# Row layout made partition-major, with set-up, support split, marking halves and block-sum pipeline rearranged across engines

A Trainium2 kernel in raw Bass, reviewed for correctness before it was run.

## The reference

~~~python
import numpy as np
import jax
import jax.numpy as jnp
def _softmax(x, axis=-1):
    return jax.nn.softmax(x, axis=axis)
def _gelu(x):
    return jax.nn.gelu(x, approximate=True)
def _silu(x):
    return jax.nn.silu(x)
def _sigmoid(x):
    return jax.nn.sigmoid(x)
def _layernorm(x, axis=-1, eps=1e-05):
    m = jnp.mean(x, axis=axis, keepdims=True)
    v = jnp.var(x, axis=axis, keepdims=True)
    return (x - m) / jnp.sqrt(v + eps)
def _scatter_add(tgt, idx, src, axis=0):
    return tgt.at[idx].add(src)
def _segment_sum(src, seg, n):
    return jax.ops.segment_sum(src, seg, n)
kernel_name = 'mk_adj_resnorm_d1_adj_r2_58db30'
def setup_inputs(seed: int=0):
    np.random.seed(seed)
    _w = jnp.asarray
    def _rec_inputs():
        import jax
        import jax.numpy as jnp
        _gk = jax.random.key(seed)
        x = -9.806e-05 + 1 * jax.random.normal(jax.random.fold_in(_gk, 1), (4096, 64), jnp.float32)
        _w = (1.0 + jnp.arange(4096, dtype=jnp.float32)) ** (-0.5)
        _w = _w / _w.mean()
        _pij = jnp.clip(0.00390625 * _w[:, None] * _w[None, :], 0.0, 1.0)
        _a = jax.random.uniform(jax.random.fold_in(_gk, 2), (4096, 4096)) < _pij
        _af = _a.astype(jnp.float32)
        adj = _af
        return (x, adj)
    x, adj = _rec_inputs()
    def _L0_gnn_setup():
        import jax, jax.numpy as jnp
        import numpy as np
        N, D_IN, D_OUT = (4096, 64, 64)
        MAX_NEIGH = 100
        DECAY = 0.5
        key = jax.random.key(seed)
        k1, k2, k3, k4 = jax.random.split(key, 4)
        stdv = 1.0 / np.sqrt(D_OUT)
        inputs = {'input': jax.random.normal(k1, (N, D_IN), dtype=jnp.float32), 'adj': jax.random.randint(k2, (N, N), 0, 2).astype(jnp.float32), 'weight': jax.random.uniform(k3, (D_IN, D_OUT), minval=-stdv, maxval=stdv, dtype=jnp.float32), 'bias': jax.random.uniform(k4, (D_OUT,), minval=-stdv, maxval=stdv, dtype=jnp.float32)}
        return inputs
    _L0_gnn_all = _L0_gnn_setup()
    _L0_gnn_in = {k: v for k, v in _L0_gnn_all.items() if k in ('weight', 'bias')}
    del _L0_gnn_all
    return {'x': x, 'adj': adj, 'L0_gnn_weight': _L0_gnn_in['weight'], 'L0_gnn_bias': _L0_gnn_in['bias']}
def reference(x, adj, L0_gnn_weight, L0_gnn_bias):
    import jax
    import jax.numpy as jnp
    def _L0_gnn_ref(input, adj, weight, bias):
        import jax, jax.numpy as jnp
        import numpy as np
        N, D_IN, D_OUT = (4096, 64, 64)
        MAX_NEIGH = 100
        DECAY = 0.5
        support = input @ weight
        mask = (adj != 0).astype(support.dtype)
        rank = jnp.cumsum(mask, axis=1)
        deg = rank[:, -1:]
        k = jnp.minimum(deg, float(MAX_NEIGH))
        pos = rank - (deg - k)
        w = mask * jnp.where(pos > 0, DECAY ** (k - pos), 0.0)
        out = w @ support + bias
        return out
    x = _layernorm(x + _L0_gnn_ref(x, adj, L0_gnn_weight, L0_gnn_bias), axis=-1)
    return x
_drawn_inputs = setup_inputs
def setup_inputs(seed=0):
    import zlib
    import numpy as np
    out = dict(_drawn_inputs(seed))
    spreads = {}
    factors = {}
    for name, (base, spread) in spreads.items():
        noise = np.random.default_rng([zlib.crc32(name.encode()), seed]).standard_normal(out[name].shape)
        drawn = base * np.exp(spread * noise) if base else spread * noise
        out[name] = jnp.asarray(drawn.astype(out[name].dtype))
    for name, factor in factors.items():
        out[name] = (out[name] * factor).astype(out[name].dtype)
    return out
~~~

## The kernel before

This version passed the check below.

~~~python
import concourse.bass as bass
from concourse import mybir
from contextlib import ExitStack
def gnn_decay_resnorm_kernel(nc: bass.Bass, x: bass.AP, adj: bass.AP, weight: bass.AP, bias: bass.AP, out: bass.AP):
    fp32, bf16, i16 = mybir.dt.float32, mybir.dt.bfloat16, mybir.dt.int16
    ALU = mybir.AluOpType
    ACT = mybir.ActivationFunctionType
    AX = mybir.AxisListType
    P = 128
    N, D = x.shape
    MAX_NEIGH = 100
    EPS = 1e-5
    LSB = 128
    REAL, CARRY, ONES = P - 2, P - 2, P - 1
    NB = -(-N // REAL)
    PAD = NB * REAL
    TILES = N // P
    U = 4
    GROUPS = TILES // U
    CHUNK = [7, 7, 7, 6, 6]
    CH0 = [0, 7, 14, 21, 27]
    K = len(CHUNK)
    CW = max(CHUNK) * P
    BY_DVE = (1, 3)
    RING = 4
    LAG = 3
    ABOVE = -LSB
    TAG = 2 ** 14
    SELF = TAG - LSB
    SCALE = 2.0 ** (127 - MAX_NEIGH)
    ONE0 = LSB * (MAX_NEIGH + 1) - TAG - (ABOVE * (REAL - 1) + SELF + ABOVE)
    assert sum(CHUNK) == NB and ONE0 == -28 * LSB
    x_rows = x.rearrange("(t p) d -> p t d", p=P)
    out_rows = out.rearrange("(t p) d -> p t d", p=P)
    ctx = ExitStack()
    with ctx:
        def sb(name, shape, dt):
            return ctx.enter_context(nc.sbuf_tensor(name, shape, dt))
        def pb(name, shape, dt):
            return ctx.enter_context(nc.psum_tensor(name, shape, dt))
        def sem(name):
            return ctx.enter_context(nc.semaphore(name))
        adj_sb = [sb(f"adj_sb{u}", [P, PAD], fp32) for u in range(U)]
        marks = [sb(f"marks{u}", [P, NB, P], bf16) for u in range(U)]
        marksT = [sb(f"marksT{n}", [P, CW], bf16) for n in range(RING)]
        weights = [sb(f"weights{n}", [P, CW], i16) for n in range(RING)]
        h64 = sb("h64", [P, NB, 64], bf16)
        h32 = sb("h32", [P, NB, 32], bf16)
        h16 = sb("h16", [P, NB, 16], bf16)
        h8 = sb("h8", [P, NB, 8], bf16)
        block_sum = sb("block_sum", [P, NB], fp32)
        c128 = sb("c128", [P, NB - 1], fp32)
        x_sb = sb("x_sb", [P, TILES, D], fp32)
        xT = sb("xT", [D, PAD], fp32)
        w_sb = sb("w_sb", [D, D], fp32)
        bias_sb = sb("bias_sb", [P, D], fp32)
        xb = sb("xb", [P, TILES, D], fp32)
        support = sb("support", [P, NB, D], fp32)
        rest = sb("rest", [P, NB, D], fp32)
        parts = sb("parts", [P, NB, 3, D], bf16)
        ident_f = sb("ident_f", [P, P], fp32)
        ident = sb("ident", [P, P], bf16)
        rule_f = sb("rule_f", [P, P], fp32)
        rule = sb("rule", [P, P], bf16)
        z = sb("z", [P, U, D], fp32)
        zx = sb("zx", [P, U, D], fp32)
        stats = sb("stats", [P, U, 6], fp32)
        mv = sb("mv", [P, U, 2], fp32)
        veps = sb("veps", [P, U], fp32)
        rstd = sb("rstd", [P, U], fp32)
        mhalf = sb("mhalf", [P, U], fp32)
        eps = sb("eps", [P, U], fp32)
        zeros = sb("zeros", [P, NB], fp32)
        ones = sb("ones", [P, NB], fp32)
        y = sb("y", [P, 2, U, D], fp32)
        tr_ps = [pb(f"tr_ps{n}", [P, 1024], bf16) for n in range(2)]
        bits_ps = pb("bits_ps", [P, 2, 1024], fp32)
        sum_ps = [pb(f"sum_ps{n}", [P, 512], fp32) for n in range(2)]
        flat_ps = bits_ps[:, :, :].rearrange("p a b -> p (a b)")
        sums = [sum_ps[n][:, 0:3 * D] for n in range(2)]
        adj_in = [sem(f"adj_in{u}") for u in range(U)]
        x_in, w_in, bias_in = sem("x_in"), sem("w_in"), sem("bias_in")
        out_done = [sem(f"out_done{n}") for n in range(2)]
        pool_step = sem("pool_step")
        consts = sem("consts")
        support_T = sem("support_T")
        xT_done = sem("xT_done")
        support_out = sem("support_out")
        split = sem("split")
        reset = sem("reset")
        masked = sem("masked")
        halved = sem("halved")
        carried = sem("carried")
        transposed = sem("transposed")
        marksT_act, marksT_dve = sem("marksT_act"), sem("marksT_dve")
        counted = sem("counted")
        weighed = sem("weighed")
        multiplied = sem("multiplied")
        summed = sem("summed")
        added = sem("added")
        bn1, bn2 = sem("bn1"), sem("bn2")
        norm = sem("norm")
        HSTEPS, NSTEPS = 5, 4
        block = ctx.enter_context(nc.Block())
        def act_copies(k):
            return len([n for n in range(k) if n not in BY_DVE])
        def dve_copies(k):
            return k - act_copies(k)
        def wait_marksT(eng, g, u, k):
            t = g * U + u
            if k in BY_DVE:
                eng.wait_ge(marksT_dve, t * dve_copies(K) + dve_copies(k + 1))
            else:
                eng.wait_ge(marksT_act, t * act_copies(K) + act_copies(k + 1))
        def back(g, u, k, lag):
            s = u * K + k - lag
            return g + s // (U * K), s // K % U, s % K
        @block.sync
        def _(sp):
            def load(g, u, first):
                if not first:
                    sp.wait_ge(masked, 2 * ((g - 1) * U + u + 1))
                sp.dma_start(adj_sb[u][:, 0:N], adj[bass.ds((g * U + u) * P, P), :]).then_inc(adj_in[u], 16)
            def store(g, half):
                sp.wait_ge(norm, NSTEPS * (g + 1))
                sp.dma_start(out_rows[:, bass.ds(g * U, U), :], y[:, half]).then_inc(out_done[half], 16)
            sp.dma_start(x_sb[:], x_rows).then_inc(x_in, 16)
            sp.dma_start(w_sb[:], weight).then_inc(w_in, 16)
            sp.dma_start(bias_sb[:], bias.rearrange("(o d) -> o d", o=1).broadcast_to([P, D])).then_inc(bias_in, 16)
            for u in range(U):
                load(0, u, True)
            for u in range(U):
                load(1, u, False)
            with sp.Fori(1, GROUPS // 2) as h:
                for i in range(2):
                    for u in range(U):
                        load(h * 2 + i, u, False)
                    store(h * 2 + i - 2, i)
            for i in range(2):
                store(GROUPS - 2 + i, i)
            for i in range(2):
                sp.wait_ge(out_done[i], 16 * GROUPS // 2)
        @block.gpsimd
        def _(pool):
            gp = nc.gpsimd
            n_step = [0]
            def step(ins):
                n_step[0] += 1
                ins.then_inc(pool_step, 1)
            def wait_steps():
                pool.wait_ge(pool_step, n_step[0])
            step(gp.memset(ident_f[:], 0.0))
            step(gp.iota(rule_f[:], pattern=[[-LSB, P]], base=ONE0, channel_multiplier=0,
                         allow_small_or_imprecise_dtypes=True))
            step(gp.memset(xT[:, N:PAD], 0.0))
            wait_steps()
            step(gp.affine_select(out=ident_f[:], in_=ident_f[:], compare_op=ALU.not_equal, fill=1.0, base=0,
                                  pattern=[[-1, P]], channel_multiplier=1))
            step(gp.affine_select(out=rule_f[:], in_=rule_f[:], compare_op=ALU.is_ge, fill=float(ABOVE), base=-ONES,
                                  pattern=[[0, P]], channel_multiplier=1))
            wait_steps()
            step(gp.affine_select(out=rule_f[:], in_=rule_f[:], compare_op=ALU.is_gt, fill=0.0, base=0,
                                  pattern=[[-1, P]], channel_multiplier=1))
            step(gp.tensor_copy(ident[:], ident_f[:]))
            wait_steps()
            step(gp.affine_select(out=rule_f[:], in_=rule_f[:], compare_op=ALU.not_equal, fill=float(SELF), base=0,
                                  pattern=[[-1, P]], channel_multiplier=1))
            wait_steps()
            step(gp.memset(rule_f[:, REAL:P], 0.0))
            wait_steps()
            gp.tensor_copy(rule[:], rule_f[:]).then_inc(consts, 1)
            for u in range(U):
                gp.memset(adj_sb[u][:, N:PAD], 0.0).then_inc(consts, 1)
                gp.memset(marks[u][:, :, CARRY:P], 1.0).then_inc(consts, 1)
            gp.memset(c128[:], float(P)).then_inc(consts, 1)
            gp.memset(parts[:], 0.0).then_inc(consts, 1)
            step(gp.memset(mhalf[:], -0.5))
            step(gp.memset(eps[:], EPS))
            step(gp.memset(zeros[:], 0.0))
            step(gp.memset(ones[:], 1.0))
            pool.wait_ge(consts, 2 * U + 3)
            R = REAL
            pool.wait_ge(support_out, 2)
            gp.tensor_copy(parts[0:R, :, 0, :], support[0:R]).then_inc(split, 1)
            pool.wait_ge(split, 1)
            gp.tensor_tensor(rest[0:R], support[0:R], parts[0:R, :, 0, :], ALU.subtract).then_inc(split, 1)
            pool.wait_ge(split, 2)
            gp.tensor_copy(parts[0:R, :, 1, :], rest[0:R]).then_inc(split, 1)
            pool.wait_ge(split, 3)
            gp.tensor_tensor(rest[0:R], rest[0:R], parts[0:R, :, 1, :], ALU.subtract).then_inc(split, 1)
            pool.wait_ge(split, 4)
            gp.tensor_copy(parts[0:R, :, 2, :], rest[0:R]).then_inc(split, 1)
            pool.wait_ge(x_in, 16)
            pool.wait_ge(bias_in, 16)
            step(gp.tensor_tensor(xb[:], x_sb[:], bias_sb[:, None, :].broadcast_to([P, TILES, D]), ALU.add))
            wait_steps()
            def normalise(g, half, stored):
                pool.wait_ge(summed, U * (g + 1))
                gp.tensor_tensor(zx[:], z[:], xb[:, bass.ds(g * U, U), :], ALU.add).then_inc(added, 1)
                pool.wait_ge(bn2, U * (g + 1))
                gp.tensor_tensor(veps[:], mv[:, :, 1], eps[:], ALU.add).then_inc(norm, 1)
                pool.wait_ge(norm, NSTEPS * g + 1)
                gp.tensor_tensor(rstd[:], veps[:], mhalf[:], ALU.pow).then_inc(norm, 1)
                if stored is not None:
                    pool.wait_ge(out_done[half], 16 * stored)
                gp.tensor_tensor(y[:, half], zx[:], mv[:, :, 0:1].broadcast_to([P, U, D]),
                                 ALU.subtract).then_inc(norm, 1)
                pool.wait_ge(norm, NSTEPS * g + 3)
                gp.tensor_tensor(y[:, half], y[:, half], rstd[:, :, None].broadcast_to([P, U, D]),
                                 ALU.mult).then_inc(norm, 1)
            def reset_carries(g):
                for u in range(U):
                    pool.wait_ge(transposed, K * (g * U + u + 1))
                    gp.tensor_tensor(marks[u][:, :, CARRY], zeros[:], ones[:], ALU.add).then_inc(reset, 1)
            reset_carries(0)
            normalise(0, 0, None)
            reset_carries(1)
            normalise(1, 1, None)
            with pool.Fori(1, GROUPS // 2) as h:
                for i in range(2):
                    reset_carries(h * 2 + i)
                    normalise(h * 2 + i, i, h)
        @block.tensor
        def _(pe):
            mm = nc.tensor.matmul
            pe.wait_ge(consts, 2 * U + 3)
            pe.wait_ge(x_in, 16)
            for h in range(2):
                if h:
                    pe.wait_ge(xT_done, h)
                for n in range(TILES // 2):
                    last = nc.tensor.transpose(flat_ps[0:D, n * P:(n + 1) * P], x_sb[:, h * TILES // 2 + n, :],
                                               ident_f[:])
                last.then_inc(support_T, 1)
            pe.wait_ge(w_in, 16)
            pe.wait_ge(xT_done, 2)
            for b in range(NB):
                dst = flat_ps[0:REAL, b * D:(b + 1) * D] if b < NB - 1 else sum_ps[0][0:REAL, 0:D]
                last = mm(dst, xT[:, b * REAL:(b + 1) * REAL], w_sb[:], start=True, stop=True)
            last.then_inc(support_T, 1)
            def transposes(g, u, k, first):
                if k == 0:
                    pe.wait_ge(carried, g * U + u + 1)
                s = u * K + k
                if s >= 2 or not first:
                    wait_marksT(pe, *back(g, u, k, 2))
                for n in range(CHUNK[k]):
                    last = nc.tensor.transpose(tr_ps[s % 2][:, n * P:(n + 1) * P],
                                               marks[u][:, CH0[k] + n, :], ident[:])
                last.then_inc(transposed, 1)
            def count(g, u, k, first):
                s = u * K + k
                wait_marksT(pe, g, u, k)
                if s >= 2 or not first:
                    pe.wait_ge(weighed, g * (U * K) + s - 1)
                else:
                    pe.wait_ge(support_out, 2)
                for c in range(0, CHUNK[k] * P, 512):
                    e = min(c + 512, CHUNK[k] * P)
                    last = mm(bits_ps[:, s % 2, c:e], rule[:], marksT[s % RING][:, c:e], start=True, stop=True)
                last.then_inc(counted, 1)
            def product(g, u, k, first):
                s = u * K + k
                pe.wait_ge(weighed, g * (U * K) + s + 1)
                if k == 0:
                    if u >= 2 or not first:
                        pe.wait_ge(summed, g * U + u - 1)
                    elif u == 0:
                        pe.wait_ge(split, 5)
                w = weights[s % RING][:].bitcast(bf16)
                for n in range(CHUNK[k]):
                    b = CH0[k] + n
                    last = mm(sums[u % 2], w[:, n * P:(n + 1) * P], parts[:, b].rearrange("p a d -> p (a d)"),
                              start=(b == 0), stop=(b == NB - 1))
                last.then_inc(multiplied, 1)
            def group(g, first):
                for u in range(U):
                    for k in range(K):
                        s = u * K + k
                        transposes(g, u, k, first)
                        for fn, lag in ((count, 1), (product, LAG)):
                            if s >= lag or not first:
                                fn(*back(g, u, k, lag), first and s >= lag)
            group(0, True)
            with pe.Fori(1, GROUPS) as g:
                group(g, False)
            for d in range(LAG):
                if d < 1:
                    count(GROUPS - 1, U - 1, K - 1, False)
                product(*back(GROUPS - 1, U - 1, K - 1, LAG - 1 - d), False)
        @block.scalar
        def _(act):
            H = N // 2
            for h in range(2):
                act.wait_ge(support_T, h + 1)
                nc.scalar.copy(xT[:, h * H:(h + 1) * H], flat_ps[0:D, 0:H]).then_inc(xT_done, 1)
            act.wait_ge(support_T, 3)
            nc.scalar.mul(support[0:REAL, 0:NB - 1, :].rearrange("p b d -> p (b d)"),
                          flat_ps[0:REAL, 0:(NB - 1) * D], SCALE).then_inc(support_out, 1)
            nc.scalar.mul(support[0:REAL, NB - 1, :], sum_ps[0][0:REAL, 0:D], SCALE).then_inc(support_out, 1)
            def copy_marks(g, u, k, first):
                s = u * K + k
                act.wait_ge(transposed, g * (U * K) + s + 1)
                if s >= RING or not first:
                    act.wait_ge(counted, g * (U * K) + s + 1 - RING)
                c = CHUNK[k] * P
                nc.scalar.copy(marksT[s % RING][:, 0:c].bitcast(fp32),
                               tr_ps[s % 2][:, 0:c].bitcast(fp32)).then_inc(marksT_act, 1)
            def weigh(g, u, k, first):
                s = u * K + k
                act.wait_ge(counted, g * (U * K) + s + 1)
                if s >= RING or not first:
                    act.wait_ge(multiplied, g * (U * K) + s + 1 - RING)
                c = CHUNK[k] * P
                nc.scalar.activation(weights[s % RING][:, 0:c], bits_ps[:, s % 2, 0:c],
                                     ACT.Relu).then_inc(weighed, 1)
            def group(g, first):
                for u in range(U):
                    for k in range(K):
                        if k not in BY_DVE:
                            copy_marks(g, u, k, first)
                        s = u * K + k
                        if s >= 1 or not first:
                            weigh(*back(g, u, k, 1), first and s >= 1)
            group(0, True)
            with act.Fori(1, GROUPS) as g:
                group(g, False)
            weigh(GROUPS - 1, U - 1, K - 1, False)
        @block.vector
        def _(dve):
            v = nc.vector
            HALF = NB // 2 + 1
            def mark(g, u, part, first):
                lo, hi = (0, HALF) if part == 0 else (HALF, NB)
                if part == 0:
                    dve.wait_ge(adj_in[u], 16 * (g + 1))
                    if not first:
                        dve.wait_ge(reset, (g - 1) * U + u + 1)
                v.tensor_scalar(marks[u][:, lo:hi, 0:REAL],
                                adj_sb[u][:, lo * REAL:hi * REAL].rearrange("p (b c) -> p b c", c=REAL),
                                0.0, 1.0, ALU.not_equal, ALU.add).then_inc(masked, 1)
            def block_sums(g, u, steps):
                t = g * U + u
                src = [marks[u], h64, h32, h16]
                dst = [h64, h32, h16, h8]
                for n in steps:
                    if n == 0:
                        dve.wait_ge(masked, 2 * t + 2)
                    else:
                        dve.wait_ge(halved, HSTEPS * t + n)
                    if n < 4:
                        w = 64 >> n
                        v.tensor_tensor(dst[n][:, :, :], src[n][:, :, 0:w], src[n][:, :, w:2 * w],
                                        ALU.add).then_inc(halved, 1)
                    elif n == 4:
                        v.tensor_reduce(block_sum[:], h8[:, :, :], AX.X, ALU.add).then_inc(halved, 1)
                    else:
                        v.tensor_tensor_scan(marks[u][:, NB - 2::-1, CARRY], block_sum[:, NB - 1:0:-1], c128[:],
                                             1.0, ALU.add, ALU.subtract).then_inc(carried, 1)
            def copy_marks(g, u, k, first):
                s = u * K + k
                dve.wait_ge(transposed, g * (U * K) + s + 1)
                if s >= RING or not first:
                    dve.wait_ge(counted, g * (U * K) + s + 1 - RING)
                c = CHUNK[k] * P
                v.tensor_copy(marksT[s % RING][:, 0:c].bitcast(fp32),
                              tr_ps[s % 2][:, 0:c].bitcast(fp32)).then_inc(marksT_dve, 1)
            def add_parts(g, u, first):
                dve.wait_ge(multiplied, K * (g * U + u + 1))
                if u == 0 and not first:
                    dve.wait_ge(added, g)
                v.tensor_reduce(z[:, u, :], sums[u % 2].rearrange("p (a d) -> p d a", a=3), AX.X,
                                ALU.add).then_inc(summed, 1)
            def statistics(g):
                dve.wait_ge(added, g + 1)
                for u in range(U):
                    v.bn_stats(stats[:, u, :], zx[:, u, :]).then_inc(bn1, 1)
            def wait_statistics(g):
                dve.wait_ge(bn1, U * (g + 1))
            def aggregate():
                for u in range(U):
                    v.bn_aggr(mv[:, u, :], stats[:, u, :]).then_inc(bn2, 1)
            def tile(g, u, first):
                tile0 = first and u == 0
                if u == 3 and not first:
                    wait_statistics(g - 1)
                mark(g, u, 0, first)
                if u == 3 and not first:
                    aggregate()
                if not tile0:
                    g1, u1 = (g, u - 1) if u else (g - 1, U - 1)
                    copy_marks(g1, u1, 1, first)
                mark(g, u, 1, first)
                block_sums(g, u, (0,))
                if not tile0:
                    copy_marks(g1, u1, 3, first)
                block_sums(g, u, (1, 2, 3, 4, 5))
                if not (first and u < 2):
                    add_parts(*((g, u - 2, first) if u >= 2 else (g - 1, u + 2, False)))
                if u == 2 and not first:
                    statistics(g - 1)
            dve.wait_ge(consts, 2 * U + 3)
            for u in range(U):
                tile(0, u, True)
            with dve.Fori(1, GROUPS) as g:
                for u in range(U):
                    tile(g, u, False)
            G = GROUPS - 1
            copy_marks(G, U - 1, 1, False)
            add_parts(G, U - 2, False)
            copy_marks(G, U - 1, 3, False)
            add_parts(G, U - 1, False)
            statistics(G)
            wait_statistics(G)
            aggregate()
_INS = ['x', 'adj', 'L0_gnn_weight', 'L0_gnn_bias']
_OUTS = [((4096, 64), 'float32')]
def kernel(**inputs):
    import numpy as _np
    import concourse.bacc as _bacc
    from concourse import mybir as _mybir
    from concourse.bass_utils import run_bass_kernel_spmd as _run
    nc = _bacc.Bacc("TRN2", target_bir_lowering=False, num_devices=1)
    arrays, args = {}, []
    for name in _INS:
        a = _np.ascontiguousarray(inputs[name])
        arrays[f"in_{name}_dram"] = a
        args.append(nc.dram_tensor(f"in_{name}_dram", a.shape, _mybir.dt.from_np(a.dtype), kind="ExternalInput").ap())
    for i, (shape, dtype) in enumerate(_OUTS):
        dt = _mybir.dt.from_np(_np.dtype(dtype))
        args.append(nc.dram_tensor(f"out_{i}_dram", shape, dt, kind="ExternalOutput").ap())
    gnn_decay_resnorm_kernel(nc, *args)
    r = _run(nc, [arrays], core_ids=[0])
    return r.results[0]["out_0_dram"]
~~~

## The change

The rewrite shortens the prologue and takes load off the Vector engine's steady loop. Rows of `x`, `adj` and `out` are assigned as `(p t)` so each partition owns contiguous rows, and the transposed `x` is scattered back to natural column order through `xT_strided`. Transposing, support and the three-way bf16 split now run in halves or quarters shared by TensorE, ScalarE and VectorE. In the loop, a padded even block count suits the fast Vector modes, one halving level is dropped, the block sum and carry of a tile run beside the next tile's marking, and VectorE keeps only one of the five `marksT` copies.

~~~diff
--- before.py
+++ after.py
@@ -12,27 +12,32 @@
     EPS = 1e-5
     LSB = 128
     REAL, CARRY, ONES = P - 2, P - 2, P - 1
     NB = -(-N // REAL)
-    PAD = NB * REAL
+    NBE = NB + NB % 2
+    PAD = NBE * REAL
     TILES = N // P
     U = 4
     GROUPS = TILES // U
     CHUNK = [7, 7, 7, 6, 6]
     CH0 = [0, 7, 14, 21, 27]
     K = len(CHUNK)
     CW = max(CHUNK) * P
-    BY_DVE = (1, 3)
+    BY_DVE = (2,)
     RING = 4
     LAG = 3
     ABOVE = -LSB
     TAG = 2 ** 14
     SELF = TAG - LSB
     SCALE = 2.0 ** (127 - MAX_NEIGH)
     ONE0 = LSB * (MAX_NEIGH + 1) - TAG - (ABOVE * (REAL - 1) + SELF + ABOVE)
     assert sum(CHUNK) == NB and ONE0 == -28 * LSB
-    x_rows = x.rearrange("(t p) d -> p t d", p=P)
-    out_rows = out.rearrange("(t p) d -> p t d", p=P)
+    x_rows = x.rearrange("(p t) d -> p t d", p=P)
+    out_rows = out.rearrange("(p t) d -> p t d", p=P)
+    adj_rows = adj.rearrange("(p t) j -> p t j", p=P)
+    QUARTER = TILES // 4
+    HB = (NB - 1) // 2
+    HALVES = [(0, HB), (HB, NB)]
     ctx = ExitStack()
     with ctx:
         def sb(name, shape, dt):
             return ctx.enter_context(nc.sbuf_tensor(name, shape, dt))
@@ -40,15 +45,14 @@
             return ctx.enter_context(nc.psum_tensor(name, shape, dt))
         def sem(name):
             return ctx.enter_context(nc.semaphore(name))
         adj_sb = [sb(f"adj_sb{u}", [P, PAD], fp32) for u in range(U)]
-        marks = [sb(f"marks{u}", [P, NB, P], bf16) for u in range(U)]
+        marks = [sb(f"marks{u}", [P, NBE, P], bf16) for u in range(U)]
         marksT = [sb(f"marksT{n}", [P, CW], bf16) for n in range(RING)]
         weights = [sb(f"weights{n}", [P, CW], i16) for n in range(RING)]
         h64 = sb("h64", [P, NB, 64], bf16)
         h32 = sb("h32", [P, NB, 32], bf16)
         h16 = sb("h16", [P, NB, 16], bf16)
-        h8 = sb("h8", [P, NB, 8], bf16)
         block_sum = sb("block_sum", [P, NB], fp32)
         c128 = sb("c128", [P, NB - 1], fp32)
         x_sb = sb("x_sb", [P, TILES, D], fp32)
         xT = sb("xT", [D, PAD], fp32)
@@ -75,17 +79,21 @@
         y = sb("y", [P, 2, U, D], fp32)
         tr_ps = [pb(f"tr_ps{n}", [P, 1024], bf16) for n in range(2)]
         bits_ps = pb("bits_ps", [P, 2, 1024], fp32)
         sum_ps = [pb(f"sum_ps{n}", [P, 512], fp32) for n in range(2)]
-        flat_ps = bits_ps[:, :, :].rearrange("p a b -> p (a b)")
+        half_ps = bits_ps[:, :, :].rearrange("p a (b d) -> p a b d", d=D)
+        xT_strided = xT[:, 0:N].rearrange("d (p t) -> d t p", t=TILES)
         sums = [sum_ps[n][:, 0:3 * D] for n in range(2)]
         adj_in = [sem(f"adj_in{u}") for u in range(U)]
         x_in, w_in, bias_in = sem("x_in"), sem("w_in"), sem("bias_in")
         out_done = [sem(f"out_done{n}") for n in range(2)]
         pool_step = sem("pool_step")
+        ident_done = sem("ident_done")
         consts = sem("consts")
-        support_T = sem("support_T")
-        xT_done = sem("xT_done")
+        parts_zero = sem("parts_zero")
+        x_turned = sem("x_turned")
+        xT_act, xT_dve = sem("xT_act"), sem("xT_dve")
+        supported = sem("supported")
         support_out = sem("support_out")
         split = sem("split")
         reset = sem("reset")
         masked = sem("masked")
@@ -99,10 +107,11 @@
         summed = sem("summed")
         added = sem("added")
         bn1, bn2 = sem("bn1"), sem("bn2")
         norm = sem("norm")
-        HSTEPS, NSTEPS = 5, 4
+        HSTEPS, NSTEPS, SPLITS = 4, 4, 5
         block = ctx.enter_context(nc.Block())
+        CONSTS = 2 * U + 3
         def act_copies(k):
             return len([n for n in range(k) if n not in BY_DVE])
         def dve_copies(k):
             return k - act_copies(k)
@@ -119,17 +128,17 @@
         def _(sp):
             def load(g, u, first):
                 if not first:
                     sp.wait_ge(masked, 2 * ((g - 1) * U + u + 1))
-                sp.dma_start(adj_sb[u][:, 0:N], adj[bass.ds((g * U + u) * P, P), :]).then_inc(adj_in[u], 16)
+                sp.dma_start(adj_sb[u][:, None, 0:N], adj_rows[:, bass.ds(g * U + u, 1), :]).then_inc(adj_in[u], 16)
             def store(g, half):
                 sp.wait_ge(norm, NSTEPS * (g + 1))
                 sp.dma_start(out_rows[:, bass.ds(g * U, U), :], y[:, half]).then_inc(out_done[half], 16)
             sp.dma_start(x_sb[:], x_rows).then_inc(x_in, 16)
             sp.dma_start(w_sb[:], weight).then_inc(w_in, 16)
-            sp.dma_start(bias_sb[:], bias.rearrange("(o d) -> o d", o=1).broadcast_to([P, D])).then_inc(bias_in, 16)
             for u in range(U):
                 load(0, u, True)
+            sp.dma_start(bias_sb[:], bias.rearrange("(o d) -> o d", o=1).broadcast_to([P, D])).then_inc(bias_in, 16)
             for u in range(U):
                 load(1, u, False)
             with sp.Fori(1, GROUPS // 2) as h:
                 for i in range(2):
@@ -151,46 +160,34 @@
                 pool.wait_ge(pool_step, n_step[0])
             step(gp.memset(ident_f[:], 0.0))
             step(gp.iota(rule_f[:], pattern=[[-LSB, P]], base=ONE0, channel_multiplier=0,
                          allow_small_or_imprecise_dtypes=True))
-            step(gp.memset(xT[:, N:PAD], 0.0))
-            wait_steps()
-            step(gp.affine_select(out=ident_f[:], in_=ident_f[:], compare_op=ALU.not_equal, fill=1.0, base=0,
-                                  pattern=[[-1, P]], channel_multiplier=1))
+            wait_steps()
+            gp.affine_select(out=ident_f[:], in_=ident_f[:], compare_op=ALU.not_equal, fill=1.0, base=0,
+                             pattern=[[-1, P]], channel_multiplier=1).then_inc(ident_done, 1)
             step(gp.affine_select(out=rule_f[:], in_=rule_f[:], compare_op=ALU.is_ge, fill=float(ABOVE), base=-ONES,
                                   pattern=[[0, P]], channel_multiplier=1))
-            wait_steps()
-            step(gp.affine_select(out=rule_f[:], in_=rule_f[:], compare_op=ALU.is_gt, fill=0.0, base=0,
-                                  pattern=[[-1, P]], channel_multiplier=1))
-            step(gp.tensor_copy(ident[:], ident_f[:]))
-            wait_steps()
-            step(gp.affine_select(out=rule_f[:], in_=rule_f[:], compare_op=ALU.not_equal, fill=float(SELF), base=0,
-                                  pattern=[[-1, P]], channel_multiplier=1))
-            wait_steps()
-            step(gp.memset(rule_f[:, REAL:P], 0.0))
-            wait_steps()
-            gp.tensor_copy(rule[:], rule_f[:]).then_inc(consts, 1)
+            gp.memset(xT[:, N:PAD], 0.0).then_inc(consts, 1)
             for u in range(U):
                 gp.memset(adj_sb[u][:, N:PAD], 0.0).then_inc(consts, 1)
                 gp.memset(marks[u][:, :, CARRY:P], 1.0).then_inc(consts, 1)
             gp.memset(c128[:], float(P)).then_inc(consts, 1)
-            gp.memset(parts[:], 0.0).then_inc(consts, 1)
+            pool.wait_ge(ident_done, 1)
+            gp.tensor_copy(ident[:], ident_f[:]).then_inc(ident_done, 1)
+            wait_steps()
+            step(gp.affine_select(out=rule_f[:], in_=rule_f[:], compare_op=ALU.is_gt, fill=0.0, base=0,
+                                  pattern=[[-1, P]], channel_multiplier=1))
+            wait_steps()
+            step(gp.affine_select(out=rule_f[:], in_=rule_f[:], compare_op=ALU.not_equal, fill=float(SELF), base=0,
+                                  pattern=[[-1, P]], channel_multiplier=1))
+            wait_steps()
+            step(gp.memset(rule_f[:, REAL:P], 0.0))
+            wait_steps()
+            gp.tensor_copy(rule[:], rule_f[:]).then_inc(consts, 1)
             step(gp.memset(mhalf[:], -0.5))
             step(gp.memset(eps[:], EPS))
             step(gp.memset(zeros[:], 0.0))
             step(gp.memset(ones[:], 1.0))
-            pool.wait_ge(consts, 2 * U + 3)
-            R = REAL
-            pool.wait_ge(support_out, 2)
-            gp.tensor_copy(parts[0:R, :, 0, :], support[0:R]).then_inc(split, 1)
-            pool.wait_ge(split, 1)
-            gp.tensor_tensor(rest[0:R], support[0:R], parts[0:R, :, 0, :], ALU.subtract).then_inc(split, 1)
-            pool.wait_ge(split, 2)
-            gp.tensor_copy(parts[0:R, :, 1, :], rest[0:R]).then_inc(split, 1)
-            pool.wait_ge(split, 3)
-            gp.tensor_tensor(rest[0:R], rest[0:R], parts[0:R, :, 1, :], ALU.subtract).then_inc(split, 1)
-            pool.wait_ge(split, 4)
-            gp.tensor_copy(parts[0:R, :, 2, :], rest[0:R]).then_inc(split, 1)
             pool.wait_ge(x_in, 16)
             pool.wait_ge(bias_in, 16)
             step(gp.tensor_tensor(xb[:], x_sb[:], bias_sb[:, None, :].broadcast_to([P, TILES, D]), ALU.add))
             wait_steps()
@@ -210,9 +207,9 @@
                                  ALU.mult).then_inc(norm, 1)
             def reset_carries(g):
                 for u in range(U):
                     pool.wait_ge(transposed, K * (g * U + u + 1))
-                    gp.tensor_tensor(marks[u][:, :, CARRY], zeros[:], ones[:], ALU.add).then_inc(reset, 1)
+                    gp.tensor_tensor(marks[u][:, 0:NB, CARRY], zeros[:], ones[:], ALU.add).then_inc(reset, 1)
             reset_carries(0)
             normalise(0, 0, None)
             reset_carries(1)
             normalise(1, 1, None)
@@ -222,23 +219,28 @@
                     normalise(h * 2 + i, i, h)
         @block.tensor
         def _(pe):
             mm = nc.tensor.matmul
-            pe.wait_ge(consts, 2 * U + 3)
+            pe.wait_ge(ident_done, 1)
             pe.wait_ge(x_in, 16)
-            for h in range(2):
-                if h:
-                    pe.wait_ge(xT_done, h)
-                for n in range(TILES // 2):
-                    last = nc.tensor.transpose(flat_ps[0:D, n * P:(n + 1) * P], x_sb[:, h * TILES // 2 + n, :],
+            for q in range(4):
+                if q >= 2:
+                    pe.wait_ge(xT_act if q == 2 else xT_dve, 1)
+                for n in range(QUARTER):
+                    last = nc.tensor.transpose(bits_ps[0:D, q % 2, n * P:(n + 1) * P], x_sb[:, q * QUARTER + n, :],
                                                ident_f[:])
-                last.then_inc(support_T, 1)
+                last.then_inc(x_turned, 1)
             pe.wait_ge(w_in, 16)
-            pe.wait_ge(xT_done, 2)
-            for b in range(NB):
-                dst = flat_ps[0:REAL, b * D:(b + 1) * D] if b < NB - 1 else sum_ps[0][0:REAL, 0:D]
-                last = mm(dst, xT[:, b * REAL:(b + 1) * REAL], w_sb[:], start=True, stop=True)
-            last.then_inc(support_T, 1)
+            pe.wait_ge(xT_act, 2)
+            pe.wait_ge(xT_dve, 2)
+            pe.wait_ge(consts, 1)
+            for h, (lo, hi) in enumerate(HALVES):
+                for b in range(lo, hi):
+                    dst = half_ps[0:REAL, h, b - lo] if b < NB - 1 else sum_ps[0][0:REAL, 0:D]
+                    last = mm(dst, xT[:, b * REAL:(b + 1) * REAL], w_sb[:], start=True, stop=True)
+                last.then_inc(supported, 1)
+            pe.wait_ge(ident_done, 2)
+            pe.wait_ge(consts, CONSTS)
             def transposes(g, u, k, first):
                 if k == 0:
                     pe.wait_ge(carried, g * U + u + 1)
                 s = u * K + k
@@ -253,9 +255,9 @@
                 wait_marksT(pe, g, u, k)
                 if s >= 2 or not first:
                     pe.wait_ge(weighed, g * (U * K) + s - 1)
                 else:
-                    pe.wait_ge(support_out, 2)
+                    pe.wait_ge(support_out, 1 + 2 * s)
                 for c in range(0, CHUNK[k] * P, 512):
                     e = min(c + 512, CHUNK[k] * P)
                     last = mm(bits_ps[:, s % 2, c:e], rule[:], marksT[s % RING][:, c:e], start=True, stop=True)
                 last.then_inc(counted, 1)
@@ -264,10 +266,11 @@
                 pe.wait_ge(weighed, g * (U * K) + s + 1)
                 if k == 0:
                     if u >= 2 or not first:
                         pe.wait_ge(summed, g * U + u - 1)
-                    elif u == 0:
-                        pe.wait_ge(split, 5)
+                if first and u == 0:
+                    pe.wait_ge(split, SPLITS * (1 + (CH0[k] + CHUNK[k] > HB)))
+                    pe.wait_ge(parts_zero, 1)
                 w = weights[s % RING][:].bitcast(bf16)
                 for n in range(CHUNK[k]):
                     b = CH0[k] + n
                     last = mm(sums[u % 2], w[:, n * P:(n + 1) * P], parts[:, b].rearrange("p a d -> p (a d)"),
@@ -289,15 +292,15 @@
                     count(GROUPS - 1, U - 1, K - 1, False)
                 product(*back(GROUPS - 1, U - 1, K - 1, LAG - 1 - d), False)
         @block.scalar
         def _(act):
-            H = N // 2
-            for h in range(2):
-                act.wait_ge(support_T, h + 1)
-                nc.scalar.copy(xT[:, h * H:(h + 1) * H], flat_ps[0:D, 0:H]).then_inc(xT_done, 1)
-            act.wait_ge(support_T, 3)
-            nc.scalar.mul(support[0:REAL, 0:NB - 1, :].rearrange("p b d -> p (b d)"),
-                          flat_ps[0:REAL, 0:(NB - 1) * D], SCALE).then_inc(support_out, 1)
+            for q in (0, 2):
+                act.wait_ge(x_turned, q + 1)
+                nc.scalar.copy(xT_strided[:, q * QUARTER:(q + 1) * QUARTER, :],
+                               bits_ps[0:D, 0, :].rearrange("d (t p) -> d t p", p=P)).then_inc(xT_act, 1)
+            for h, (lo, hi) in enumerate(HALVES):
+                act.wait_ge(supported, h + 1)
+                nc.scalar.mul(support[0:REAL, lo:lo + HB, :], half_ps[0:REAL, h], SCALE).then_inc(support_out, 1)
             nc.scalar.mul(support[0:REAL, NB - 1, :], sum_ps[0][0:REAL, 0:D], SCALE).then_inc(support_out, 1)
             def copy_marks(g, u, k, first):
                 s = u * K + k
                 act.wait_ge(transposed, g * (U * K) + s + 1)
@@ -328,36 +331,53 @@
             weigh(GROUPS - 1, U - 1, K - 1, False)
         @block.vector
         def _(dve):
             v = nc.vector
-            HALF = NB // 2 + 1
-            def mark(g, u, part, first):
-                lo, hi = (0, HALF) if part == 0 else (HALF, NB)
-                if part == 0:
+            MARK_HALVES = [(0, NB // 2), (NB // 2, NBE)]
+            def turned_x(q):
+                dve.wait_ge(x_turned, q + 1)
+                v.tensor_copy(xT_strided[:, q * QUARTER:(q + 1) * QUARTER, :],
+                              bits_ps[0:D, 1, :].rearrange("d (t p) -> d t p", p=P)).then_inc(xT_dve, 1)
+            def split_support(h):
+                lo, hi = HALVES[h]
+                whole, left = support[0:REAL, lo:hi, :], rest[0:REAL, lo:hi, :]
+                part = [parts[0:REAL, lo:hi, n, :] for n in range(3)]
+                if h == 0:
+                    dve.wait_ge(parts_zero, 1)
+                dve.wait_ge(support_out, 1 + 2 * h)
+                v.tensor_copy(part[0], whole).then_inc(split, 1)
+                dve.wait_ge(split, SPLITS * h + 1)
+                v.tensor_tensor(left, whole, part[0], ALU.subtract).then_inc(split, 1)
+                dve.wait_ge(split, SPLITS * h + 2)
+                v.tensor_copy(part[1], left).then_inc(split, 1)
+                dve.wait_ge(split, SPLITS * h + 3)
+                v.tensor_tensor(left, left, part[1], ALU.subtract).then_inc(split, 1)
+                dve.wait_ge(split, SPLITS * h + 4)
+                v.tensor_copy(part[2], left).then_inc(split, 1)
+            def mark(g, u, half, first):
+                lo, hi = MARK_HALVES[half]
+                if half == 0:
                     dve.wait_ge(adj_in[u], 16 * (g + 1))
                     if not first:
                         dve.wait_ge(reset, (g - 1) * U + u + 1)
                 v.tensor_scalar(marks[u][:, lo:hi, 0:REAL],
                                 adj_sb[u][:, lo * REAL:hi * REAL].rearrange("p (b c) -> p b c", c=REAL),
                                 0.0, 1.0, ALU.not_equal, ALU.add).then_inc(masked, 1)
-            def block_sums(g, u, steps):
+            def halve(g, u, n):
                 t = g * U + u
-                src = [marks[u], h64, h32, h16]
-                dst = [h64, h32, h16, h8]
-                for n in steps:
-                    if n == 0:
-                        dve.wait_ge(masked, 2 * t + 2)
-                    else:
-                        dve.wait_ge(halved, HSTEPS * t + n)
-                    if n < 4:
-                        w = 64 >> n
-                        v.tensor_tensor(dst[n][:, :, :], src[n][:, :, 0:w], src[n][:, :, w:2 * w],
-                                        ALU.add).then_inc(halved, 1)
-                    elif n == 4:
-                        v.tensor_reduce(block_sum[:], h8[:, :, :], AX.X, ALU.add).then_inc(halved, 1)
-                    else:
-                        v.tensor_tensor_scan(marks[u][:, NB - 2::-1, CARRY], block_sum[:, NB - 1:0:-1], c128[:],
-                                             1.0, ALU.add, ALU.subtract).then_inc(carried, 1)
+                if n == 0:
+                    dve.wait_ge(masked, 2 * t + 2)
+                else:
+                    dve.wait_ge(halved, HSTEPS * t + n)
+                src, dst, w = (marks[u], h64, h32)[n], (h64, h32, h16)[n], 64 >> n
+                v.tensor_tensor(dst[:, :, :], src[:, 0:NB, 0:w], src[:, 0:NB, w:2 * w], ALU.add).then_inc(halved, 1)
+            def sum_blocks(g, u):
+                dve.wait_ge(halved, HSTEPS * (g * U + u) + 3)
+                v.tensor_reduce(block_sum[:], h16[:, :, :], AX.X, ALU.add).then_inc(halved, 1)
+            def carry(g, u):
+                dve.wait_ge(halved, HSTEPS * (g * U + u) + 4)
+                v.tensor_tensor_scan(marks[u][:, NB - 2::-1, CARRY], block_sum[:, NB - 1:0:-1], c128[:],
+                                     1.0, ALU.add, ALU.subtract).then_inc(carried, 1)
             def copy_marks(g, u, k, first):
                 s = u * K + k
                 dve.wait_ge(transposed, g * (U * K) + s + 1)
                 if s >= RING or not first:
@@ -379,37 +399,53 @@
                 dve.wait_ge(bn1, U * (g + 1))
             def aggregate():
                 for u in range(U):
                     v.bn_aggr(mv[:, u, :], stats[:, u, :]).then_inc(bn2, 1)
+            def before(g, u, lag):
+                return (g, u - lag) if u >= lag else (g - 1, u - lag + U)
             def tile(g, u, first):
-                tile0 = first and u == 0
+                last = before(g, u, 1)
+                done = not (first and u <= 1)
                 if u == 3 and not first:
                     wait_statistics(g - 1)
                 mark(g, u, 0, first)
                 if u == 3 and not first:
                     aggregate()
-                if not tile0:
-                    g1, u1 = (g, u - 1) if u else (g - 1, U - 1)
-                    copy_marks(g1, u1, 1, first)
+                if done:
+                    sum_blocks(*last)
                 mark(g, u, 1, first)
-                block_sums(g, u, (0,))
-                if not tile0:
-                    copy_marks(g1, u1, 3, first)
-                block_sums(g, u, (1, 2, 3, 4, 5))
-                if not (first and u < 2):
-                    add_parts(*((g, u - 2, first) if u >= 2 else (g - 1, u + 2, False)))
+                if done:
+                    carry(*last)
                 if u == 2 and not first:
                     statistics(g - 1)
-            dve.wait_ge(consts, 2 * U + 3)
+                halve(g, u, 0)
+                if first and u == 0:
+                    halve(g, u, 1)
+                    halve(g, u, 2)
+                    sum_blocks(g, u)
+                    carry(g, u)
+                    return
+                halve(g, u, 1)
+                copy_marks(*last, 2, first and u <= 1)
+                halve(g, u, 2)
+                if not (first and u < 2):
+                    add_parts(*before(g, u, 2), first)
+            v.memset(parts[96:P], 0.0).then_inc(parts_zero, 1)
+            for q in (1, 3):
+                turned_x(q)
+            dve.wait_ge(consts, CONSTS - 1)
             for u in range(U):
                 tile(0, u, True)
+                if u < 2:
+                    split_support(u)
             with dve.Fori(1, GROUPS) as g:
                 for u in range(U):
                     tile(g, u, False)
             G = GROUPS - 1
-            copy_marks(G, U - 1, 1, False)
+            sum_blocks(G, U - 1)
+            carry(G, U - 1)
+            copy_marks(G, U - 1, 2, False)
             add_parts(G, U - 2, False)
-            copy_marks(G, U - 1, 3, False)
             add_parts(G, U - 1, False)
             statistics(G)
             wait_statistics(G)
             aggregate()
~~~

## The check

The check is the build for the chip, then a run in the instruction-level simulator with its race detector on. The run must end, and the outputs must be finite and agree with the reference within bounds. The ways it can end:

A. it passes
B. a data race: two accesses to the same memory (SBUF, PSUM or DRAM) that nothing orders, a PSUM bank conflict among them
C. a semaphore race: a wait that different increments can meet, or an increment or clear that is not ordered with a wait and can change what the wait sees
D. deadlock or hang: instructions wait on each other for ever, whether the build finds the cycle, the simulator stops, or the run times out
E. NaN or inf turns up in an output or on the way
F. wrong values: finite, but they differ from the reference by more than the check allows
G. a read of memory that was never written or still holds another tile's data, or an access out of bounds
H. the build refuses the kernel: no space, an operand or instruction that the hardware rules do not allow, or a check of the builder such as low-precision accumulation
I. the chip stops the program with an error

## The review, before the run

**Layout.** NB=33, NBE=34, PAD=4284. Tile t now holds rows 32p+t for `x_sb`, `adj_rows`, `xb` and `out_rows` alike, so the residual and the output agree. The transpose of `x_sb[:, t, :]` has column p equal to row 32p+t. `xT_strided[d,t,p]` is `xT[d,32p+t]`, so neighbour columns stay in natural order. Blocks reach column 4158, and Pool zeroes 4096 to 4284.

**bits_ps in the prologue.** Quarters 0 and 2 use half 0 and are read by ScalarE. Quarters 1 and 3 use half 1 and are read by VectorE. Reuse is held by `pe.wait_ge(xT_act if q == 2 else xT_dve, 1)`. The support matmuls wait for both counts at 2. Each half is two whole banks, so the two readers and the writer never share one. The first `count` into half 0 waits `support_out` 1, and into half 1 waits 3. The first product into `sum_ps[0]` comes after that second count in PE order, so ScalarE's read of block 32 is over.

**Constant counts.** `consts` gets 1 (xT) + 8 + 1 (c128) + 1 (rule) = 11 = CONSTS, all from Pool in order. PE's `consts>=1` therefore means the xT pad. VectorE's 10 means everything but `rule`. PE takes all 11 and `ident_done` 2 before it transposes marks. The old `reset` semaphore already relied on Pool increments arriving in order.

**parts.** VectorE zeroes partitions 96 to 127 and waits `parts_zero` before writing 0 to 125, so rows 126 and 127 stay zero. `split` makes 5 increments per half. Chunk ends are 7, 14, 21, 27 and 33 against HB=16, so k=0,1 wait for 5 and later chunks for 10. The second split runs after `tile(0,1)`. That tile needs only transposes up to s=2, and PE first demands 10 at product 2 (s=5), so there is no cycle. `split_support(1)` waits `support_out` 3, which covers block 32.

**halved, carried.** Each tile makes 4 increments: three `halve` calls, then `sum_blocks`. Delayed into tile t+1, `sum_blocks(t)` still precedes `halve(t+1,0)`, so the waits 4t+n stay exact. `h64`, `h32` and `h16` are each rewritten only after a wait that proves the old read finished. `block_sum` is rewritten after `copy_marks`, whose `transposed` wait follows PE's wait on `carried`. Tile (0,0) does its own sum and carry, and `done` skips the repeat at (0,1).

**Carry column.** `halve(t,0)` must see 1.0. Pool resets after all five transposes of the old tile, and `mark` waits `reset`. Block sum is 126+count+2, and `c128` removes 128. Partial sums up to 16 are exact in bf16.

**Deadlock in the loop.** In tile t, VectorE issues carry(t-1), which frees PE for transposes 0 to 2 of tile t-1. VectorE then copies k=2. `add_parts(t-2)` needs product 5t-6, reached at PE step 5(t-1)+2, before PE needs that copy's count. Product k=0 of tile t-1 waits `summed` t-2, supplied during tile t-1. `statistics(g-1)` needs `added` g, which follows the `add_parts` at (g,1). The tail handles tile 31's carry, copy and sums.

**marksT.** With `BY_DVE=(2,)` there are 4 ScalarE increments and 1 VectorE increment per tile, and `wait_marksT` derives both. The ring of 4 is guarded by `counted`.

**Shapes and space.** `MARK_HALVES` ends at 34*126 = PAD, which is initialised. The reversed scan still starts at block 31. SBUF is about 195 kB per partition of roughly 208 KiB, and PSUM uses exactly 8 banks. `adj_sb[u][:, None, 0:N]` matches the [128,1,4096] source.

**Least trust.** ScalarE and VectorE write interleaved 32-byte runs of `xT` with no mutual order, and output stores of successive groups interleave in DRAM. The elements are disjoint. Only a detector that compares bounding ranges instead of bytes would object.

A 86%, B 5%, C 2%, D 2%, E 0.5%, F 2%, G 0.5%, H 1.5%, I 0.5%.
Forecast: A.

## The result

The version passed the check.

## Which parts matter

Each of these was run through the same check:

- the change without its part at lines 123 to 164 (from `sp.dma_start(adj_sb[u][:, 0:N], adj[bass.ds((g * U + u) * P, P), :]).t`) of the kernel before: deadlocked ("DeadlockException: Deadlock detected! / simulate(): machine quiescent with 30 timeline(s) still parked — deadlock: /   core 0 I-1361: parked on SemWait { wait: SyncWait { sync_type: semaphore, id: 113, ant_name: Some("x_turned"), wait_mode: sem_ge_imm, wait_value: Some(1), wait_reg: None }, receive_overhead_ns: 8 }")

## Why

The pass covers the whole kernel. The points below say which lines carry it, and the slips named were not run unless stated.

**Row layout.** `x_rows`, `adj_rows` and `out_rows` all use `(p t)`, so partition p of tile t is row 32p+t for the load, the residual and the store. The neighbour axis must stay in natural order, and `xT_strided` writes column p of transpose t to `xT` column 32p+t. Had the adjacency load kept the old rows, finite sums would have been added to the wrong residual rows.

**bits_ps in set-up.** Of the transposed quarters, ScalarE reads those in half 0 and VectorE those in half 1. TensorE refills them behind `pe.wait_ge(xT_act if q == 2 else xT_dve, 1)`, and the support matmuls wait for 2 on both. The first counts then wait `1 + 2 * s`: 1 for half 0 and 3 for half 1. The 3 also covers ScalarE's read of block 32 from `sum_ps[0]` before the first product writes there.

**Split in halves.** Each half gives 5 increments of `split`. Chunks ending at 7 and 14 wait for 5; those ending at 21, 27 and 33 wait for 10. `split_support(1)` stands right after tile (0,1). If it stood after tile (0,2), TensorE would wait at its third product, in step 5, for `split` 10. VectorE, earlier in its own order, would wait in `copy_marks` of tile (0,2) for `transposed` 8, so neither could move.

Every dependent step of the split waits on its predecessor's increment. The Trainium skill's VectorE page reports stale reads when one Vector instruction reads what the previous one wrote with no semaphore between.

**Delayed block sum.** Each tile makes 4 increments of `halved`. `sum_blocks(*last)` and `carry(*last)` both precede `halve(g, u, 0)`, so 4t+3 and 4t+4 can only be met by tile t. Were both issued after that halve, its increment would meet the carry's wait for 4t+4 before the block sum had finished. `done` keeps tile (0,1) from repeating the sum and carry that tile (0,0) already did.

**Padding.** `MARK_HALVES` covers 34 blocks and `adj_sb` is zeroed to `PAD`. The halvings, the reset and the carry scan stay within 33 blocks, so block 33 never enters a sum. Partial sums reach 16, which bf16 holds exactly.

**Constants.** `consts` gets 11 increments in Pool order: the `xT` pad first and `rule` last. That is why TensorE may wait for 1 and VectorE for `CONSTS - 1`.

**The run with a part left out.** Lines 123 to 164 hold the old select for `ident_f`, counted in `pool_step`; the new one counts in `ident_done`. In TensorE's code, `pe.wait_ge(ident_done, 1)` stands before the transposes that increment `x_turned`. ScalarE's first wait is for `x_turned` 1, the wait the message prints; VectorE's first is for 2. So ScalarE waits for TensorE, and TensorE for an increment the restored lines do not make. The message does not print the `ident_done` wait; that link is read from the code.

**Not settled.** That run stopped in set-up, so it says nothing about the row layout in the same part. No run isolates the split, the delayed carry or the padding, and nothing shown measures speed.

## On a chip

The pass gives no timings, so whether the even block count and the lighter Vector load pay off on a chip is open; the skill's SBUF page says Vector instructions in two-port modes and GpSimd block each other, which bears on that. The ordering rests on the semaphores and on each engine's program order, and no chip run is shown.

## The review in hindsight

The forecast was right. What decided it was counting the loop across engines: in "In tile t, VectorE issues carry(t-1), which frees PE for transposes 0 to 2 of tile t-1", the review followed the moved carry through the copy, the products and `summed`, and found no wait that closes a cycle. It also placed the second split against the third product, where a later position would have closed a cycle.

Its least trusted place, the interleaved writes of `xT` by ScalarE and VectorE and the interleaved stores, was accepted by the detector in this run.

Two moved pieces got no line. The `bias` load now follows the four first adjacency loads, and Pool no longer waits on `consts` before `xb`. Both are safe: the bias load still precedes the loads that wait on `masked`, and `wait_steps()` after `xb` covers `zeros`, `ones`, `mhalf` and `eps`. The phrase "transposes 0 to 2" is one short, since transpose 3 waits only on ScalarE's copy of chunk 1; that changes nothing.

## What to carry to other kernels

When set-up work moves to new semaphores, check that each new wait has its increment in the same edit: here, putting back one part of the old set-up code left the program parked for ever. The wait a deadlock message prints may be several steps from the missing increment, so follow it back through each engine's code order. When dependent steps stay on one Vector engine, keep a semaphore wait between them, since the skill's VectorE page reports stale reads without one.
